# A change to a kernel

A Trainium2 kernel in raw Bass. Each change is traced through the code before it is run; then its result is given, and at the end why.

## The kernel

This version passes the check below. Parts that the changes do not touch are left out, as marked.

~~~python
# ... lines 1 to 3 stand in the diff
F32 = mybir.dt.float32
F32R = mybir.dt.float32r
BF16 = mybir.dt.bfloat16
U32 = mybir.dt.uint32
U16 = mybir.dt.uint16
I32 = mybir.dt.int32
F8 = mybir.dt.float8e4
ALU = mybir.AluOpType
ACT = mybir.ActivationFunctionType
AX = mybir.AxisListType
B, S, D = 8, 256, 128
T = B * S
P = 128
NT = T // P
CH = 512
NC = T // CH
TC = CH // P
BC = CH // S
H, HD = 16, 8
PAIRS = H // 2
# ... lines 24 to 29 stand in the diff
EPS = 1e-5
E = 8
# ... lines 32 to 35 left out
ONE_BF16 = 0x3F80
# ... lines 37 to 39 left out
SLOTS = (E - 1) * REGION + BLOCKS * P
ROW = D + 2
WCOLS = 2 * FF + MT * D + 2 * MT
# ... lines 43 to 48 stand in the diff
        self.engine, self.semaphore, self.n = engine, semaphore, 0
    def then(self, instruction):
        instruction.then_inc(self.semaphore, 1)
        self.n += 1
    def wait(self):
        self.engine.wait_ge(self.semaphore, self.n)
def flamingo(nc, a, out):
    ctx = ExitStack()
    with ctx:
        def sb(name, shape, dt=F32):
            return ctx.enter_context(nc.sbuf_tensor(name, shape, dt))
        def sem(name):
            return ctx.enter_context(nc.semaphore(name))
        x = sb("x", [P, NT, D])
        xn = sb("xn", [P, NT, D])
        xT = sb("xT", [P, T])
        ident = sb("ident", [P, P])
        identb = sb("identb", [P, P], BF16)
        stats = sb("stats", [P, NT, 6])
        meanvar = sb("meanvar", [P, NT, 2])
        rstd = sb("rstd", [P, NT])
        minus_half = sb("minus_half", [P, NT])
# ... lines 71 to 78 stand in the diff
        ew2 = sb("ew2", [P, 4, 3 * D])
        eb2 = sb("eb2", [P, 3 * D])
        choice_rows = sb("choice_rows", [P, 6])
        eb2_parts = sb("eb2_parts", [P, 2, 3 * D], BF16)
        eb2_rows = sb("eb2_rows", [P, 2, 3 * D], BF16)
        sw1 = sb("sw1", [P, 2, 96])
        sb1 = sb("sb1", [96, 1])
# ... lines 86 to 90 left out
        shared_w = sb("shared_w", [P, 4])
        iota24 = sb("iota24", [P, 24])
        fw1 = sb("fw1", [P, 2 * D])
        fb1 = sb("fb1", [P, 2])
# ... lines 95 to 100 stand in the diff
        ctxT = sa("ctxT", [P, T])
# ... lines 102 to 125 left out
        def sm(name, shape, dt=F32):
            return stage_b.enter_context(nc.sbuf_tensor(name, shape, dt))
        hidden = sm("hidden", [P, 2, 4, NC, CH])
        hidden_end = nc.sbuf_base
        chosen = sm("chosen", [P, 2, 4, NC, CH], F8)
        shared_h = sm("shared_h", [96, NC, CH])
        soft = sm("soft", [P, 3, 2, CH])
        v = sm("v", [P, NC, CH])
        weight = sm("weight", [P, 2, NC, CH])
        sig_g = sm("sig_g", [P, 3, CH])
        sig_a = sm("sig_a", [P, 3, CH])
        halt = sm("halt", [P, CH])
        unmasked = sm("unmasked", [P, 2, CH])
# ... lines 139 to 156 stand in the diff
            return stage_c.enter_context(nc.sbuf_tensor(name, shape, dt))
        ctxT2 = sc("ctxT2", [P, T])
        ctxm = sc("ctxm", [P, NT, D])
# ... lines 160 to 169 left out
        before, ones = route_b[:, 0:P], route_b[:, P:2 * P]
# ... lines 171 to 212 left out
        psum = ctx.enter_context(nc.psum_tensor("psum", [P, 8, CH], F32))
        bank = [psum[:, i, :] for i in range(8)]
# ... lines 215 to 217 left out
        slots = [("max", 0, 0), ("max", 0, 1)]
# ... lines 219 to 232 left out
        xn_ready = sem("xn_ready")
        xT_psum = sem("xT_psum")
        xT_ready = sem("xT_ready")
# ... lines 236 to 243 left out
        v_aug_ready = sem("v_aug_ready")
        s1_ready = sem("s1_ready")
        max_done = sem("max_done")
# ... lines 247 to 249 left out
        exp_done = sem("exp_done")
# ... lines 251 to 253 left out
        x1_ready = sem("x1_ready")
        dve_step = sem("dve_step")
        pool_step = sem("pool_step")
        out_done = sem("out_done")
# ... lines 258 to 264 stand in the diff
        gap_ready = sem("gap_ready")
        exp_gap_ready = sem("exp_gap_ready")
# ... lines 267 to 273 stand in the diff
        weight_ready = sem("weight_ready")
        hidden_psum = sem("hidden_psum")
        gelu_done = sem("gelu_done")
        masked_first = sem("masked_first")
        masked_second = sem("masked_second")
# ... lines 279 to 284 left out
        state_ready = sem("state_ready")
# ... lines 286 to 330 left out
        back_in = [sem(f"back_in{c}") for c in range(NC)]
# ... lines 332 to 338 stand in the diff
            return slice(c * CH, (c + 1) * CH)
        ROUTE_AT = (5, 7)
# ... lines 341 to 346 stand in the diff
        def _(sp):
            xv = a["x"].rearrange("(t p) f -> p t f", p=P)
            sp.dma_start(x[:, 0:TC, :], xv[:, 0:TC, :]).then_inc(x_in[0], 16)
            for dst, src in ((ident, a["ident"]), (wqT, a["wqT"]), (wkT, a["wkT"]), (wvT, a["wvT"])):
                sp.dma_start(dst[:], src).then_inc(consts_in, 16)
            sp.dma_start(ctxT[:], a["ctxT"]).then_inc(ctx_in, 16)
            for c in range(1, NC):
                sp.dma_start(x[:, c * TC:(c + 1) * TC, :], xv[:, c * TC:(c + 1) * TC, :]).then_inc(x_in[c], 16)
            for dst, src in ((rw1, "rw1"), (rw2, "rw2"), (rb1, "rb1"), (ew1, "ew1"), (eb1, "eb1"), (ew2, "ew2"), (eb2, "eb2"),
                             (choice_rows, "choice_rows"), (sw1, "sw1"), (sb1, "sb1"), (sw2, "sw2"), (sb2, "sb2"), (hw2, "hw2"),
                             (mu, "mu"), (iota24, "iota24"), (fw1, "fw1"), (fb1, "fb1"), (fw2, "fw2")):
                sp.dma_start(dst[:], a[src]).then_inc(weights_in, 16)
# ... lines 359 to 364 stand in the diff
                sp.wait_ge(parts_ready, c + 1)
                pc = parts[:, c]
                for s, r0, r1, lo in ((0, 0, 3, 0), (0, 3, 4, 2), (0, 4, 6, 1)):
                    sp.dma_start(stacked[s, :, r0:r1, chunk(c)], pc[:, s, lo:lo + r1 - r0, :]).then_inc(stacked_out[c], 16)
                for r0, r1, part in ((0, 3, 2), (3, 5, 1), (5, 6, 0)):
                    sp.dma_start(stacked[1, :, r0:r1, chunk(c)],
                                 pc[:, 1, part:part + 1, :].to_broadcast([P, r1 - r0, CH])).then_inc(stacked_out[c], 16)
            def stack_in(c):
                sp.wait_ge(stacked_out[c], 96)
                for h in range(2):
                    rows = slice(64 * h, 64 * h + ROWS)
# ... lines 376 to 399 left out
            for b in range(3, B):
# ... lines 401 to 408 stand in the diff
            sp.dma_start(ctxT2[:], a["ctxT"]).then_inc(ctx2_in, 16)
            cv = a["ctx"].rearrange("(t p) f -> p t f", p=P)
            for c in range(NC):
                sp.dma_start(ctxm[:, c * TC:(c + 1) * TC, :], cv[:, c * TC:(c + 1) * TC, :]).then_inc(ctx2_in, 16)
# ... lines 413 to 454 left out
        def _(pool):
# ... lines 456 to 476 left out
            def add_output_bias():
                pool.wait_ge(bo_gated, 1)
                pool.wait_ge(parts_ready, NC)
                for c in range(NC):
                    pool.wait_ge(xn_ready, c + 1)
                    xc = x[:, c * TC:(c + 1) * TC, :]
# ... lines 483 to 488 stand in the diff
                    steps.wait()
                    for k in range(2):
                        rows = choice_rows[:, 3 * k + i:3 * k + i + 1]
# ... lines 492 to 505 left out
            for b in range(B):
# ... lines 507 to 510 left out
                for s in range(2):
                    dst = v_aug[:, b % BC].rearrange("p k (g a j) c -> p (k g) a j c", a=2, j=4)
                    src = v_all[:, 2 * b:2 * b + 2].rearrange("p t (g a j) d -> p (t g) a j d", a=2, j=4)
                    nc.gpsimd.tensor_copy(dst[:, :, s, :, 16 * s:16 * s + HD], src[:, :, s]).then_inc(v_aug_ready, 1)
# ... lines 515 to 517 left out
                if b > BC and b % BC == 0:
# ... lines 519 to 540 stand in the diff
                pool.wait_ge(weighed, c + 1)
                pool.wait_ge(second_rows, c + 1)
                pool.wait_ge(xn_ready, 3 * NC + c + 1)
# ... lines 544 to 562 left out
        def _(act):
# ... lines 564 to 568 left out
            for c in range(NC):
                act.wait_ge(xT_psum, c + 1)
                nc.scalar.copy(xT[:, chunk(c)], bank[4 * (c % 2)][:]).then_inc(xT_ready, 1)
                act.wait_ge(qkv_psum, c + 1)
                for s in range(2):
                    if c >= 1:
                        act.wait_ge(qk_used, 2 * (c - 1) + s + 1)
# ... lines 576 to 581 stand in the diff
                    if b:
                        act.wait_ge(max_rows_in[h], 64 * b)
                    nc.scalar.copy(maxT[:, h, :], s2[n % 2].bitcast(BF16)[0:16, 0:S]).then_inc(exp_done, 1)
                else:
                    g = GROUPS * b + h // 4
                    if h % 4 == 0 and g >= 2:
# ... lines 588 to 623 stand in the diff
            def softplus(it, c):
# ... lines 625 to 631 left out
            def sigmoids(it, c):
                n = NC * it + c
                if n:
                    act.wait_ge(state_ready, n)
# ... lines 636 to 638 left out
                for i, (dst, bias) in enumerate(outs):
                    w = gate_use(it, c) + i
# ... lines 641 to 648 stand in the diff
                    sigmoids(it, c)
            for c in range(NC):
                for m in range(2):
# ... lines 652 to 654 left out
                    nc.scalar.activation(w2t[:, m, :], bank[m][:], ACT.Gelu, bias=fb1[:, m:m + 1]).then_inc(refine_h_ready, 1)
# ... lines 656 to 708 left out
        def _(dve):
            steps = Chain(dve, dve_step)
            def layer_norm_stats(c):
                for t in range(c * TC, (c + 1) * TC):
                    steps.then(nc.vector.bn_stats(stats[:, t, :], x[:, t, :]))
                steps.wait()
                for t in range(c * TC, (c + 1) * TC):
                    last = nc.vector.bn_aggr(meanvar[:, t, :], stats[:, t, :])
                last.then_inc(stats_ready, 1)
            def layer_norm_apply(c, n):
                dve.wait_ge(rstd_ready, n)
                for t in range(c * TC, (c + 1) * TC):
                    last = nc.vector.tensor_scalar(xn[:, t, :], x[:, t, :], meanvar[:, t, 0:1], rstd[:, t:t + 1],
                                                   ALU.subtract, ALU.mult)
                last.then_inc(xn_ready, 1)
# ... lines 724 to 798 left out
            for b in range(B):
                for p in range(PAIRS):
# ... lines 801 to 804 left out
                    if b > 1 and b % BC == 1:
# ... lines 806 to 863 stand in the diff
                    dve.wait_ge(soft_psum, u + 1)
                    nc.vector.tensor_scalar(soft[:, k, c % 2, :], bank[2 + u % 3][:], sb2[:, 1:2] if k == 0 else 0.0, CAP,
                                            ALU.add, ALU.min).then_inc(capped_ready, 1)
# ... lines 867 to 877 left out
# ... lines 878 to 883 stand in the diff
            def first_step(c):
                s = [soft[:, k, c % 2, :] for k in range(3)]
                t = [w1t[:, k, :] for k in range(3)]
# ... lines 887 to 912 left out
            def second_step(c):
# ... lines 914 to 935 left out
# ... lines 936 to 943 stand in the diff
# ... lines 944 to 1089 left out
        def _(pe):
# ... lines 1091 to 1151 left out
            def keep_busy(dst, times, first=False):
                for _ in range(times):
                    nc.tensor.matmul(dst, identb[:], parts[:, 0, 0, 0, 0:S], start=first, stop=False, skip_group_check=True)
            def project(b):
                pe.wait_ge(attn_ready, b + 1)
                for q in range(2):
                    for half in range(2):
# ... lines 1159 to 1164 stand in the diff
# ... lines 1165 to 1171 left out
            for b in range(B):
                for h in range(H):
# ... lines 1174 to 1178 left out
                    if h in PAIR_AFTER:
                        n = PAIRS * b + LEAD + PAIR_AFTER.index(h)
                        if n < B * PAIRS:
                            if n % (BC * PAIRS) == 0:
                                pe.wait_ge(stacks_in[n // (BC * PAIRS)], 64)
                            if b and h in FILL:
                                if h == 0 and b >= 2:
                                    pe.wait_ge(x1_ready, b - 1)
                                keep_busy(o[b % 2][:, S:2 * S], FILL[h])
                            scores_by_query(n // PAIRS, n % PAIRS)
                    if b == B - 2 and 8 <= h <= 12:
# ... lines 1190 to 1265 stand in the diff
                    return nc.tensor.matmul(dst, sw2[:, cols], shared_h[:, c, :], start=True, stop=True)
                nc.tensor.matmul(dst, eb2_rows[:, k - 1, cols], routeT[:, c, :], start=True, stop=False)
# ... lines 1268 to 1270 left out
            def soft_parts(it, c):
# ... lines 1272 to 1274 left out
                pe.wait_ge(masked_second, 4 * n + 4)
# ... lines 1276 to 1279 left out
                    controller(bank[2 + u % 3][:], k, 1, c).then_inc(soft_psum, 1)
# ... lines 1281 to 1286 stand in the diff
                    if i == 0:
                        last = nc.tensor.matmul(dst, hw2[:], shared_h[:, c, :], start=True, stop=True)
                    else:
# ... lines 1290 to 1297 stand in the diff
            pe.wait_ge(fb2_ready, 1)
            for c in range(NC):
                pe.wait_ge(state_ready, NC + c + 1)
# ... lines 1301 to 1313 left out
                last.then_inc(refined_psum, 1)
# ... lines 1315 to 1321 stand in the diff
            pe.wait_ge(refine_h_ready, 2 * NC)
            def rows_to_columns(c):
                pe.wait_ge(xn_ready, 3 * NC + c + 1)
                if c:
                    pe.wait_ge(xT_ready, 3 * NC + c)
# ... lines 1327 to 1339 left out
            def route_ranks(c):
# ... lines 1341 to 1344 left out
                at = RANK_AT + c * GR * E
# ... lines 1346 to 1447 left out
def lay_out(i, np):
    x = i["x"].reshape(T, D)
    context = i["ctx_1024"].reshape(T, D)
    wo = np.zeros((4, 2, 16, 2, D), np.float32)
    wo[:, :, :HD] = i["L0_xattn_Wo"].reshape(D, 2, 2, 4, HD).transpose(3, 2, 4, 1, 0)
# ... lines 1453 to 1459 stand in the diff
            choice_rows[32 * k + E * r:32 * k + E * r + E, 3 * k + r] = 1
# ... lines 1461 to 1467 stand in the diff
    sw2 = np.zeros((96, 3 * D), np.float32)
# ... lines 1469 to 1471 left out
    slots = np.zeros((SLOTS, ROW), np.float32)
# ... lines 1473 to 1478 left out
    route_b[:, P:] = ONE_BF16
    seen0 = np.ascontiguousarray(np.broadcast_to((REGION // P * e8).astype(np.float32).view(np.uint32) >> 16, (P, E))).astype(np.uint16)
# ... lines 1481 to 1487 stand in the diff
        "sw1": sw1, "sb1": np.concatenate([f["shared_b1"], f["halt_b1"]])[:, None], "sw2": sw2,
        "sb2": f["shared_b2"].reshape(3, P).T, "hw2": hw2, "hb2": f["halt_b2"], "mu": f["mu"][:, None],
        "shared_w": f["shared_weight"].reshape(1), "iota24": np.broadcast_to(np.tile(np.arange(E, dtype=np.float32), 3), (P, 24)),
# ... lines 1491 to 1525 left out
~~~

## The check

Each version is built for the chip and then run in the instruction-level simulator with its race detector on. The run must end, and the outputs must be finite and agree with the reference within bounds. A version can fail by a data race, a semaphore race, a deadlock, NaN or inf, wrong values, a read of memory that it has not written, or a refusal by the build. The simulator fills memory that was never written with NaN and refuses most reads of bytes that still belong to an earlier tile.

## Change 1, to the kernel above

~~~diff
--- before.py
+++ after.py
@@ -1,3 +1,4 @@
+import math
 from contextlib import ExitStack
 import concourse.bass as bass
 from concourse import mybir
@@ -24,6 +25,7 @@
 GROUPS = H // 4
 PAIR_AFTER = (0, 2, 4, 6, 8, 10, 12, 14)
 MAXIMA_AFTER = (1, 9)
+COPY_AFTER = (6, 7, 13)
 FILL = {0: 3, 2: 1, 4: 1, 6: 1, 8: 4, 10: 3, 12: 2}
 LEAD = PAIRS + 4
 ROWS = 6 * HD
@@ -43,6 +45,7 @@
 B1_AT, B2_AT, W3_AT = 2 * FF, 2 * FF + MT, 2 * FF + 2 * MT
 W_BUFS, X_BUFS = 4, 8
 AHEAD = 3
+L = NC - 1
 GR = 2 * TC
 class Chain:
     def __init__(self, engine, semaphore):
@@ -71,8 +74,8 @@
         gates = sb("gates", [P, 4])
         tg = sb("tg", [P, 4])
         rw1 = sb("rw1", [P, 32])
-        rw2 = sb("rw2", [32, E])
-        rb1 = sb("rb1", [32, 1])
+        rw2 = sb("rw2", [P, E])
+        rb1 = sb("rb1", [P, 1])
         rb2 = sb("rb2", [P, E])
         ew1 = sb("ew1", [P, 2, E * HID])
         eb1 = sb("eb1", [P, 4])
@@ -95,6 +98,9 @@
         fw2 = sb("fw2", [P, 2, D])
         iw = sb("iw", [P, D])
         fb2 = sb("fb2", [P, D])
+        choice_sel = sb("choice_sel", [P, 2, 4, P], BF16)
+        weight_sel = sb("weight_sel", [P, 2, P], BF16)
+        euler = sb("euler", [P, 8])
         stage_a = ctx.enter_context(ExitStack())
         def sa(name, shape, dt=F32):
             return stage_a.enter_context(nc.sbuf_tensor(name, shape, dt))
@@ -139,18 +145,15 @@
         routeT = sm("routeT", [P, NC, CH], BF16)
         w1t = sm("w1t", [P, 3, CH])
         w2t = sm("w2t", [P, 2, CH])
-        hf = hidden[:].rearrange("p k j c n -> p (k j c n)")
-        route = hf[:, 0:2048].rearrange("p (t n) -> p t n", n=P)
-        routeT32 = hf[:, 2048:4096].rearrange("p (c n) -> p c n", n=CH)
-        router_h = hf[0:32, 4096:6144].rearrange("p (c n) -> p c n", n=CH)
-        logits = hf[:, 6144:6272].rearrange("p (t n) -> p t n", n=E)
-        top = hf[:, 6272:6400].rearrange("p (t n) -> p t n", n=E)
-        top_at = hf[:, 6400:6528].rearrange("p (t n) -> p t n", n=E).bitcast(U32)
-        top_atf = hf[:, 6528:6560].rearrange("p (t n) -> p t n", n=2)
-        gap = hf[:, 6560:6576]
-        w_first = hf[:, 6576:6592]
-        choice_sel = hf[:, 6656:6656 + 512].bitcast(BF16).rearrange("p (k j n) -> p k j n", k=2, j=4)
-        weight_sel = hf[:, 7168:7168 + 256].rearrange("p (k n) -> p k n", k=2)
+        logits = sm("logits", [P, NT, E])
+        top = sm("top", [P, NT, E])
+        top_at = sm("top_at", [P, NT, E], U32)
+        top_atf = sm("top_atf", [P, NT, 2])
+        gap = sm("gap", [P, NT])
+        exp_gap = sm("exp_gap", [P, NT])
+        shares1 = sm("shares1", [P, NT, 2])
+        router_h = w1t[:, 0, :]
+        route = w1t[:, 1:3, :].rearrange("p a n -> p (a n)").bitcast(BF16).rearrange("p (t n) -> p t n", n=P)
         stage_b.close()
         stage_c = ExitStack()
         def sc(name, shape, dt=F32):
@@ -258,7 +261,7 @@
         weights_in = sem("weights_in")
         route_zero = sem("route_zero")
         eb2_ready = sem("eb2_ready")
-        selectors_in = sem("selectors_in")
+        logits_read = sem("logits_read")
         router_psum = sem("router_psum")
         router_h_ready = sem("router_h_ready")
         logits_psum = sem("logits_psum")
@@ -267,7 +270,7 @@
         route_ready = sem("route_ready")
         routeT_psum = sem("routeT_psum")
         routeT_ready = sem("routeT_ready")
-        routeT32_ready = sem("routeT32_ready")
+        chosen_odd_ready = sem("chosen_odd_ready")
         chosen_psum = sem("chosen_psum")
         chosen_ready = sem("chosen_ready")
         weight_psum = sem("weight_psum")
@@ -332,7 +335,7 @@
         added = sem("added")
         fb2_ready = sem("fb2_ready")
         N_CONSTS = 9
-        N_WEIGHTS = 23
+        N_WEIGHTS = 25
         N_SMALL2 = 8
         block = ctx.enter_context(nc.Block())
         def chunk(c):
@@ -341,6 +344,31 @@
         RANK_AT = NT * E
         TOTAL_AT = RANK_AT + NC * GR * E
         READS = tuple((step, c) for c in range(NC) for step in ("choose", "slots"))
+        routing = [("logits", 0, 0), ("logits", 2, 0), ("logits", 3, 0)]
+        for c in range(NC):
+            routing += [("routeT", c, 0)] + [("chosen", c, i) for i in range(8)] + [("weight", c, k) for k in range(2)]
+        def routing_bank(name, c, i=0):
+            if name == "logits" and c == 1:
+                return bank[4]
+            return bank[5 + routing.index((name, c, i)) % 3]
+        def by_scalar(c, i):
+            return c == 0 or i % 2 == 0
+        def last_read(name, c, i=0):
+            if name == "logits" and c == 1:
+                return exp_done, len(slots)
+            n = routing.index((name, c, i))
+            if n < 3:
+                return ((exp_done, len(slots)), (x1_ready, B - 1), (x1_ready, B))[n]
+            was, d, j = routing[n - 3]
+            if was == "logits":
+                return logits_read, d + 1
+            if was == "routeT":
+                return routeT_ready, d + 1
+            if was == "weight":
+                return weight_ready, 2 * d + j + 1
+            if by_scalar(d, j):
+                return chosen_ready, j + 1 if d == 0 else 8 + 4 * (d - 1) + j // 2 + 1
+            return chosen_odd_ready, 4 * (d - 1) + j // 2 + 1
         def gate_use(it, c):
             return (4 + 3 * it) * c + 4 * NC * it
         @block.sync
@@ -359,6 +387,8 @@
             for dst, src in ((rb2, "rb2"), (hb2, "hb2"), (iw, "iw"), (fb2, "fb2")):
                 sp.dma_start(dst[:], a[src].partition_broadcast(P)).then_inc(weights_in, 16)
             sp.dma_start(shared_w[:, 0:1], a["shared_w"].partition_broadcast(P)).then_inc(weights_in, 16)
+            sp.dma_start(choice_sel[:].bitcast(U16), a["choice_sel"]).then_inc(weights_in, 16)
+            sp.dma_start(weight_sel[:].bitcast(U16), a["weight_sel"]).then_inc(weights_in, 16)
             for h in range(2):
                 sp.dma_start(ks[64 * h + ROWS:64 * h + ROWS + 2, :, :].bitcast(U16), a["key_ones"].rearrange("r (p n) -> r p n", p=PAIRS)).then_inc(key_ones, 16)
             def stack_out(c):
@@ -401,8 +431,6 @@
                 place_maxima(b, 0)
                 place_maxima(b, 1)
             sp.wait_ge(x1_ready, B)
-            sp.dma_start(choice_sel.bitcast(U16), a["choice_sel"]).then_inc(selectors_in, 16)
-            sp.dma_start(weight_sel, a["weight_sel"]).then_inc(selectors_in, 16)
             sp.dma_start(sorted_x.rearrange("(a b) f -> a (b f)", a=16 * (SLOTS // P)),
                          a["slots"].rearrange("(a b) f -> a (b f)", a=16 * (SLOTS // P))).then_inc(slots_cleared, 16)
             sp.wait_ge(gate_psum, gate_use(1, NC))
@@ -483,6 +511,11 @@
                     nc.gpsimd.tensor_tensor(xc, xc, bo[:].rearrange("p (o f) -> p o f", o=1).to_broadcast([P, TC, D]), ALU.add).then_inc(xb_ready, 1)
             def scale_weights():
                 pool.wait_ge(weights_in, 16 * N_WEIGHTS)
+                nc.gpsimd.memset(route, 0.0).then_inc(route_zero, 1)
+                steps.then(nc.gpsimd.memset(euler[:, 0:4], math.e))
+                steps.then(nc.gpsimd.memset(euler[:, 4:8], 1.0 / math.e))
+                steps.wait()
+                steps.then(nc.gpsimd.tensor_tensor(shared_w[:, 1:2], euler[:, 4:5], shared_w[:, 0:1], ALU.pow))
                 for i in range(3):
                     part = eb2_parts[:, 0, :]
                     steps.then(nc.gpsimd.tensor_copy(part, eb2[:]))
@@ -519,22 +552,29 @@
                     rstd_of_chunk(1, b // BC - 2)
             rstd_of_chunk(1, NC - 2)
             rstd_of_chunk(1, NC - 1)
-            pool.wait_ge(xn_ready, 2 * NC)
-            nc.gpsimd.memset(route, 0.0).then_inc(route_zero, 1)
+            for c in range(NC):
+                pool.wait_ge(gap_ready, c + 1)
+                tc = slice(c * TC, (c + 1) * TC)
+                nc.gpsimd.tensor_tensor(exp_gap[:, tc], euler[:, 0:TC], gap[:, tc], ALU.pow).then_inc(exp_gap_ready, 1)
+            for c in range(NC):
+                pool.wait_ge(chosen_ready, 8 + 4 * c)
+                pool.wait_ge(chosen_odd_ready, 4 * c)
+                for j in range(4):
+                    pool.wait_ge(masked_first, 4 * c + j + 1)
+                    h1 = hidden[:, 1, j, c, :]
+                    nc.gpsimd.tensor_tensor(h1, h1, chosen[:, 1, j, c, :], ALU.mult).then_inc(masked_second, 1)
             for c in range(NC):
                 pool.wait_ge(xn_ready, NC + c + 1)
                 pool.wait_ge(xT_psum, NC + c + 1)
                 pool.wait_ge(fb2_ready, 1)
                 xc = xn[:, c * TC:(c + 1) * TC, :]
                 steps.then(nc.gpsimd.tensor_tensor(xc, xc, fb2[:].rearrange("p (o f) -> p o f", o=1).to_broadcast([P, TC, D]), ALU.add))
-            pool.wait_ge(chosen_ready, 16)
-            for it in range(2):
-                for c in range(NC):
-                    n = it * NC + c
-                    for j in range(4):
-                        e = 4 * n + j
-                        pool.wait_ge(gelu_done, 5 * n + j + 1)
-                        nc.gpsimd.tensor_tensor(hidden[:, 1, j, c, :], unmasked[:, e % 2, :], chosen[:, 1, j, c, :], ALU.mult).then_inc(masked_second, 1)
+            for c in range(NC):
+                n = NC + c
+                for j in range(4):
+                    e = 4 * n + j
+                    pool.wait_ge(gelu_done, 5 * n + j + 1)
+                    nc.gpsimd.tensor_tensor(hidden[:, 1, j, c, :], unmasked[:, e % 2, :], chosen[:, 1, j, c, :], ALU.mult).then_inc(masked_second, 1)
             rstd_of(2)
             def send_rows(c, groups):
                 pool.wait_ge(slots_ready, c + 1)
@@ -576,6 +616,10 @@
                     ps = bank[4 * (c % 2) + 1 + s]
                     nc.scalar.activation(qk[:, s, :], ps[:], ACT.Identity, bias=qk_bias[:, s:s + 1]).then_inc(qk_high, 1)
                     nc.scalar.activation(parts[:, c, s, 2, :], ps[:], ACT.Identity, bias=qk_bias[:, s:s + 1]).then_inc(qk_high, 1)
+            def copy_columns(c):
+                act.wait_ge(xT_psum, NC + c + 1)
+                act.wait_ge(v_aug_ready, 4 * (c + 1))
+                nc.scalar.copy(xT[:, chunk(c)], bank[min(c, 2)][:]).then_inc(xT_ready, 1)
             for n, (what, b, h) in enumerate(slots):
                 act.wait_ge(s2_ready, n + 1)
                 if what == "max":
@@ -588,36 +632,55 @@
                         act.wait_ge(pv_done, g - 1)
                     nc.scalar.activation(probs[:, g % 2, h % 4, :, :], s2[n % 2].rearrange("p (k q) -> p k q", k=2), ACT.Exp,
                                          scale=float(HD) ** -0.5).then_inc(exp_done, 1)
+                    if b == B - 1 and h in COPY_AFTER:
+                        copy_columns(COPY_AFTER.index(h))
             act.wait_ge(weights_in, 16 * N_WEIGHTS)
-            for c in range(NC):
-                act.wait_ge(xT_psum, NC + c + 1)
-                nc.scalar.copy(xT[:, chunk(c)], bank[c][:]).then_inc(xT_ready, 1)
-            act.wait_ge(x1_ready, B)
-            for c in range(NC):
-                act.wait_ge(router_psum, c + 1)
-                nc.scalar.activation(router_h[:, c, :], bank[4 + c % 2][0:32, :], ACT.Gelu, bias=rb1[:, 0:1]).then_inc(router_h_ready, 1)
-            nc.scalar.activation(shared_w[:, 1:2], shared_w[:, 0:1], ACT.Exp, scale=-1.0)
-            act.wait_ge(gap_ready, 1)
-            nc.scalar.activation(w_first, gap, ACT.Exp).then_inc(exp_gap_ready, 1)
-            for c in range(NC):
-                act.wait_ge(routeT32_ready, c + 1)
-                nc.scalar.copy(routeT[:, c, :], routeT32[:, c, :]).then_inc(routeT_ready, 1)
-            for n in range(0, 8 * NC, 2):
-                k, j, c = n % 8 // 4, n % 4, n // 8
-                act.wait_ge(chosen_psum, n + 1)
-                nc.scalar.activation(chosen[:, k, j, c, :], bank[4 + n % 4][:], ACT.Copy, saturate=False).then_inc(chosen_ready, 1)
-            for n in range(2 * NC):
-                act.wait_ge(weight_psum, n + 1)
-                nc.scalar.copy(weight[:, n % 2, n // 2, :], bank[n % 4][:]).then_inc(weight_ready, 1)
             steps = Chain(act, act_step)
-            def gelus(it, c):
-                n = NC * it + c
+            def first_gelu(c, j):
+                m = 5 * c + j
+                act.wait_ge(hidden_psum, m + 1)
+                if j < 4:
+                    nc.scalar.activation(hidden[:, 1, j, c, :], bank[m % 2][:], ACT.Gelu, bias=eb1[:, j:j + 1]).then_inc(gelu_done, 1)
+                else:
+                    nc.scalar.activation(shared_h[:, c, :], bank[m % 2][0:96, :], ACT.Gelu, bias=sb1[:, 0:1]).then_inc(gelu_done, 1)
+            def router_gelu(rows, n):
+                act.wait_ge(router_psum, n)
+                nc.scalar.activation(router_h[rows, :], bank[3][rows, :], ACT.Gelu, bias=rb1[rows, 0:1]).then_inc(router_h_ready, 1)
+            def copy_route(c):
+                act.wait_ge(routeT_psum, c + 1)
+                nc.scalar.copy(routeT[:, c, :], routing_bank("routeT", c).bitcast(BF16)[:, 0:CH]).then_inc(routeT_ready, 1)
+            def keep_choice(c, i):
+                act.wait_ge(chosen_psum, 8 * c + i + 1)
+                nc.scalar.activation(chosen[:, i // 4, i % 4, c, :], routing_bank("chosen", c, i), ACT.Copy, saturate=False).then_inc(chosen_ready, 1)
+            def keep_weights(c):
+                for k in range(2):
+                    act.wait_ge(weight_psum, 2 * c + k + 1)
+                    nc.scalar.copy(weight[:, k, c, :], routing_bank("weight", c, k)).then_inc(weight_ready, 1)
+            router_gelu(slice(0, 32 * L), L)
+            for j in range(5):
+                first_gelu(0, j)
+            first_gelu(1, 0)
+            first_gelu(1, 1)
+            copy_columns(L)
+            first_gelu(1, 2)
+            router_gelu(slice(32 * L, P), NC)
+            first_gelu(1, 3)
+            first_gelu(1, 4)
+            for c in range(NC):
+                copy_route(c)
+                for i in range(8):
+                    if by_scalar(c, i):
+                        keep_choice(c, i)
+                    if c + 2 < NC and i < 5:
+                        first_gelu(c + 2, i)
+                keep_weights(c)
+            def gelus(c):
+                n = NC + c
                 for j in range(4):
                     e = 4 * n + j
                     act.wait_ge(hidden_psum, 5 * n + j + 1)
-                    if e >= 2:
-                        act.wait_ge(masked_first, e - 1)
-                        act.wait_ge(masked_second, e - 1)
+                    act.wait_ge(masked_first, e - 1)
+                    act.wait_ge(masked_second, e - 1)
                     nc.scalar.activation(unmasked[:, e % 2, :], bank[(5 * n + j) % 2][:], ACT.Gelu, bias=eb1[:, j:j + 1]).then_inc(gelu_done, 1)
                 act.wait_ge(hidden_psum, 5 * n + 5)
                 nc.scalar.activation(shared_h[:, c, :], bank[(5 * n + 4) % 2][0:96, :], ACT.Gelu, bias=sb1[:, 0:1]).then_inc(gelu_done, 1)
@@ -641,8 +704,9 @@
                     act.wait_ge(gate_psum, w + 1)
                     nc.scalar.activation(dst[:] if i == 0 else dst, bank[5 + w % 3][:], ACT.Sigmoid, bias=bias).then_inc(sigmoid_done, 1)
             for it in range(2):
-                for c in range(NC):
-                    gelus(it, c)
+                if it:
+                    for c in range(NC):
+                        gelus(c)
                 for c in range(NC):
                     nc.scalar.preload_act_table_set("natural_log_exp_and_others")
                     softplus(it, c)
@@ -806,58 +870,88 @@
                         if p == 3:
                             dve.wait_ge(x1_ready, b - 1)
                             layer_norm_stats(b // BC - 1)
-                        if p == 6:
+                        if p == (4 if b == B - 1 else 6):
                             layer_norm_apply(b // BC - 1, NC + b // BC)
                     maxima_of(PAIRS * b + LEAD + p)
             normalise(B - 1)
             residual(B - 1)
+            def choose_experts(c):
+                tc = slice(c * TC, (c + 1) * TC)
+                dve.wait_ge(logits_psum, c + 1)
+                nc.vector.tensor_tensor(logits[:, tc, :], routing_bank("logits", c)[:, 0:TC * E].rearrange("p (t e) -> p t e", e=E),
+                                        rb2[:].rearrange("p (o e) -> p o e", o=1).to_broadcast([P, TC, E]), ALU.add).then_inc(logits_read, 1)
+                dve.wait_ge(logits_read, c + 1)
+                for t in range(c * TC, (c + 1) * TC):
+                    steps.then(nc.vector.max(top[:, t, :], logits[:, t, :]))
+                steps.wait()
+                nc.vector.tensor_tensor(gap[:, tc], top[:, tc, 1], top[:, tc, 0], ALU.subtract).then_inc(gap_ready, 1)
+                for t in range(c * TC, (c + 1) * TC):
+                    steps.then(nc.vector.max_index(top_at[:, t, :], top[:, t, :], logits[:, t, :]))
+                steps.wait()
+                steps.then(nc.vector.tensor_copy(top_atf[:, tc, :], top_at[:, tc, 0:2]))
+                steps.wait()
+                for k in range(2):
+                    steps.then(nc.vector.tensor_tensor(route[:, tc, 32 * k:32 * k + 24],
+                                                       iota24[:].rearrange("p (o e) -> p o e", o=1).to_broadcast([P, TC, 24]),
+                                                       top_atf[:, tc, k:k + 1].to_broadcast([P, TC, 24]), ALU.is_equal))
+            def weigh_choices(c):
+                tc = slice(c * TC, (c + 1) * TC)
+                sh = shares1[:, tc, :]
+                dve.wait_ge(exp_gap_ready, c + 1)
+                steps.then(nc.vector.tensor_scalar(gap[:, tc], exp_gap[:, tc], 1.0, None, ALU.add))
+                steps.wait()
+                steps.then(nc.vector.reciprocal(gap[:, tc], gap[:, tc]))
+                steps.wait()
+                steps.then(nc.vector.tensor_scalar(sh[:, :, 0], gap[:, tc], shared_w[:, 3:4], None, ALU.mult))
+                steps.wait()
+                steps.then(nc.vector.tensor_tensor(sh[:, :, 1], sh[:, :, 0], exp_gap[:, tc], ALU.mult))
+                steps.wait()
+                for r in range(3):
+                    part = route[:, tc, 64 + r:P:32]
+                    last = nc.vector.tensor_copy(part, sh)
+                    if r == 2:
+                        last.then_inc(route_ready, 1)
+                        break
+                    steps.then(last)
+                    steps.wait()
+                    steps.then(nc.vector.tensor_tensor(sh, sh, part, ALU.subtract))
+                    steps.wait()
             dve.wait_ge(x1_ready, B)
-            layer_norm_stats(NC - 1)
-            layer_norm_apply(NC - 1, 2 * NC)
-            dve.wait_ge(logits_psum, 1)
+            layer_norm_stats(L)
             dve.wait_ge(weights_in, 16 * N_WEIGHTS)
-            steps.then(nc.vector.tensor_tensor(logits, bank[6][:, 0:NT * E].rearrange("p (t e) -> p t e", e=E),
-                                               rb2[:].rearrange("p (o e) -> p o e", o=1).to_broadcast([P, NT, E]), ALU.add))
-            steps.wait()
-            for t in range(NT):
-                steps.then(nc.vector.max(top[:, t, :], logits[:, t, :]))
-            steps.wait()
-            for t in range(NT):
-                steps.then(nc.vector.max_index(top_at[:, t, :], top[:, t, :], logits[:, t, :]))
-            nc.vector.tensor_tensor(gap, top[:, :, 1], top[:, :, 0], ALU.subtract).then_inc(gap_ready, 1)
-            steps.wait()
-            steps.then(nc.vector.tensor_copy(top_atf, top_at[:, :, 0:2]))
-            steps.wait()
+            dve.wait_ge(eb2_ready, 1)
             dve.wait_ge(route_zero, 1)
-            for k in range(2):
-                nc.vector.tensor_tensor(route[:, :, 32 * k:32 * k + 24], iota24[:].rearrange("p (o e) -> p o e", o=1).to_broadcast([P, NT, 24]),
-                                        top_atf[:, :, k:k + 1].to_broadcast([P, NT, 24]), ALU.is_equal)
-            dve.wait_ge(exp_gap_ready, 1)
             steps.then(nc.vector.tensor_scalar(shared_w[:, 2:3], shared_w[:, 1:2], 1.0, None, ALU.add))
-            steps.then(nc.vector.tensor_scalar(gap, w_first, 1.0, None, ALU.add))
             steps.wait()
             steps.then(nc.vector.reciprocal(shared_w[:, 2:3], shared_w[:, 2:3]))
-            steps.then(nc.vector.reciprocal(gap, gap))
             steps.wait()
             steps.then(nc.vector.tensor_tensor(shared_w[:, 3:4], shared_w[:, 2:3], shared_w[:, 1:2], ALU.mult))
-            steps.wait()
-            steps.then(nc.vector.tensor_scalar(route[:, :, 64], gap, shared_w[:, 3:4], None, ALU.mult))
-            steps.wait()
-            nc.vector.tensor_tensor(route[:, :, 96], route[:, :, 64], w_first, ALU.mult).then_inc(route_ready, 1)
-            for c in range(NC):
-                dve.wait_ge(routeT_psum, c + 1)
-                nc.vector.tensor_copy(routeT32[:, c, :], bank[c][:]).then_inc(routeT32_ready, 1)
-            for n in range(1, 8 * NC, 2):
-                k, j, c = n % 8 // 4, n % 4, n // 8
-                dve.wait_ge(chosen_psum, n + 1)
-                nc.vector.tensor_copy(chosen[:, k, j, c, :], bank[4 + n % 4][:], saturate=False).then_inc(routeT32_ready, 1)
-            dve.wait_ge(chosen_ready, 4 * NC)
-            dve.wait_ge(weight_psum, 2 * NC)
+            choose_experts(0)
+            layer_norm_apply(L, 2 * NC)
+            choose_experts(1)
+            weigh_choices(0)
+            choose_experts(2)
+            weigh_choices(1)
+            choose_experts(L)
+            weigh_choices(2)
+            weigh_choices(L)
             def mask_first(it, c):
+                if not it:
+                    dve.wait_ge(chosen_ready, 8 + 4 * c)
+                    dve.wait_ge(chosen_odd_ready, 4 * c)
                 for j in range(4):
                     e = 4 * (NC * it + c) + j
                     dve.wait_ge(gelu_done, 5 * (NC * it + c) + j + 1)
-                    nc.vector.tensor_tensor(hidden[:, 0, j, c, :], unmasked[:, e % 2, :], chosen[:, 0, j, c, :], ALU.mult).then_inc(masked_first, 1)
+                    src = unmasked[:, e % 2, :] if it else hidden[:, 1, j, c, :]
+                    nc.vector.tensor_tensor(hidden[:, 0, j, c, :], src, chosen[:, 0, j, c, :], ALU.mult).then_inc(masked_first, 1)
+            def keep_odd_choices(c):
+                for i in range(1, 8, 2):
+                    dve.wait_ge(chosen_psum, 8 * c + i + 1)
+                    nc.vector.tensor_copy(chosen[:, i // 4, i % 4, c, :], routing_bank("chosen", c, i), saturate=False).then_inc(chosen_odd_ready, 1)
+            mask_first(0, 0)
+            for c in range(1, NC):
+                keep_odd_choices(c)
+                mask_first(0, c)
             def softplus(it, c):
                 def capped(k):
                     u = 3 * (NC * it + c) + k
@@ -878,6 +972,7 @@
             def scale_first(c):
                 s = [soft[:, k, c % 2, :] for k in range(3)]
                 dve.wait_ge(soft_done, 3 * c + 3)
+                dve.wait_ge(weight_ready, 2 * c + 2)
                 steps.then(nc.vector.tensor_scalar(s[0], s[0], shared_w[:, 2:3], None, ALU.mult))
                 steps.then(nc.vector.tensor_tensor(s[1], s[1], weight[:, 0, c, :], ALU.mult))
                 steps.then(nc.vector.tensor_tensor(s[2], s[2], weight[:, 1, c, :], ALU.mult))
@@ -936,8 +1031,9 @@
                 steps.wait()
                 nc.vector.tensor_tensor(xc, xc, t[0], ALU.add).then_inc(state_ready, 1)
             for it in range(2):
-                for c in range(NC):
-                    mask_first(it, c)
+                if it:
+                    for c in range(NC):
+                        mask_first(it, c)
                 for c in range(NC):
                     softplus(it, c)
                     (scale_second if it else scale_first)(c)
@@ -1159,6 +1255,16 @@
                         last = nc.tensor.matmul(o[b % 2][:, q * D:(q + 1) * D], attnT[:, b % 2, half, q * P:(q + 1) * P], wo[:, half, :],
                                                 start=(half == 0), stop=(half == 1))
                 last.then_inc(y_psum, 1)
+            def transpose_chunk(c, norm, at):
+                pe.wait_ge(xn_ready, NC * norm + c + 1)
+                for t in range(TC):
+                    last = nc.tensor.transpose(bank[at][:, t * P:(t + 1) * P], xn[:, c * TC + t, :], ident[:])
+                last.then_inc(xT_psum, 1)
+            def router(c):
+                if c == 0:
+                    pe.wait_ge(weights_in, 16 * N_WEIGHTS)
+                pe.wait_ge(xT_ready, NC + c + 1)
+                nc.tensor.matmul(bank[3][32 * c:32 * c + 32, :], rw1[:], xT[:, chunk(c)], start=True, stop=True).then_inc(router_psum, 1)
             pe.wait_ge(qk_high, 4 * NC)
             pe.wait_ge(v_ready, NC)
             pe.wait_ge(stacks_in[0], 64)
@@ -1190,76 +1296,92 @@
                         keep_busy(o[b % 2][:, S:2 * S], 1)
                     if b == B - 1:
                         if h == 0:
+                            pe.wait_ge(x1_ready, b - 1)
                             pe.wait_ge(max_done, PAIRS * B)
-                        keep_busy(bank[0][:, 0:S], 1, True)
+                        if h <= 12:
+                            keep_busy(o[b % 2][:, S:2 * S], 1)
+                        if h == 4:
+                            transpose_chunk(0, 1, 0)
+                            transpose_chunk(1, 1, 1)
+                        if h == 10:
+                            router(0)
+                            router(1)
+                        if h == 12:
+                            transpose_chunk(2, 1, 2)
+                        if h == 15:
+                            router(2)
                     if h % 4 == 1 and h > 4:
                         weigh_values(b, h // 4 - 1)
                     if h == 8 and b > 0:
                         project(b - 1)
             weigh_values(B - 1, GROUPS - 1)
-            def transpose_chunk(c, norm, first):
-                pe.wait_ge(xn_ready, NC * norm + c + 1)
+            def hidden_unit(it, c, j):
+                m = 5 * (NC * it + c) + j
+                if m == 0:
+                    pe.wait_ge(xT_ready, NC + 2)
+                if m >= 2:
+                    pe.wait_ge(gelu_done, m - 1)
+                if j < 4:
+                    w, dst = ew1[:, :, j * P:(j + 1) * P], bank[m % 2][:]
+                else:
+                    w, dst = sw1, bank[m % 2][0:96, :]
+                last = nc.tensor.matmul(dst, w[:, 0, :], xT[:, chunk(c)], start=True, stop=not it)
+                if it:
+                    last = nc.tensor.matmul(dst, w[:, 1, :], v[:, c, :], start=False, stop=True)
+                last.then_inc(hidden_psum, 1)
+            def router_logits(c):
+                pe.wait_ge(*last_read("logits", c))
                 for t in range(TC):
-                    last = nc.tensor.transpose(bank[first + c][:, t * P:(t + 1) * P], xn[:, c * TC + t, :], ident[:])
-                last.then_inc(xT_psum, 1)
-            pe.wait_ge(max_done, PAIRS * B)
-            for c in range(NC - 1):
-                transpose_chunk(c, 1, 0)
+                    last = nc.tensor.matmul(routing_bank("logits", c)[:, t * E:(t + 1) * E], router_h[32 * c:32 * c + 32, t * P:(t + 1) * P],
+                                            rw2[32 * c:32 * c + 32, :], start=True, stop=True)
+                last.then_inc(logits_psum, 1)
+            def transpose_route(c):
+                pe.wait_ge(route_ready, c + 1)
+                pe.wait_ge(*last_read("routeT", c))
+                dst = routing_bank("routeT", c).bitcast(BF16)
+                for t in range(TC):
+                    last = nc.tensor.transpose(dst[:, t * P:(t + 1) * P], route[:, c * TC + t, :], identb[:])
+                last.then_inc(routeT_psum, 1)
+            def spread_choice(c, i):
+                pe.wait_ge(*last_read("chosen", c, i))
+                nc.tensor.matmul(routing_bank("chosen", c, i), choice_sel[:, i // 4, i % 4, :], routeT[:, c, :],
+                                 start=True, stop=True).then_inc(chosen_psum, 1)
+            def spread_weights(c):
+                for k in range(2):
+                    pe.wait_ge(*last_read("weight", c, k))
+                    nc.tensor.matmul(routing_bank("weight", c, k), weight_sel[:, k, :], routeT[:, c, :],
+                                     start=True, stop=True).then_inc(weight_psum, 1)
+            for j in range(3):
+                hidden_unit(0, 0, j)
             project(B - 1)
-            pe.wait_ge(weights_in, 16 * N_WEIGHTS)
-            pe.wait_ge(x1_ready, B)
-            transpose_chunk(NC - 1, 1, 0)
-            for c in range(NC):
-                pe.wait_ge(xT_ready, NC + c + 1)
-                if c >= 2:
-                    pe.wait_ge(router_h_ready, c - 1)
-                nc.tensor.matmul(bank[4 + c % 2][0:32, :], rw1[:], xT[:, chunk(c)], start=True, stop=True).then_inc(router_psum, 1)
-            for c in range(NC):
-                pe.wait_ge(router_h_ready, c + 1)
-                for t in range(TC):
-                    n = c * TC + t
-                    last = nc.tensor.matmul(bank[6][:, n * E:(n + 1) * E], router_h[:, c, t * P:(t + 1) * P], rw2[:], start=True, stop=True)
-            last.then_inc(logits_psum, 1)
-            pe.wait_ge(route_ready, 1)
-            pe.wait_ge(selectors_in, 32)
-            for c in range(NC):
-                for t in range(TC):
-                    last = nc.tensor.transpose(bank[c][:, t * P:(t + 1) * P], route[:, c * TC + t, :], ident[:])
-                last.then_inc(routeT_psum, 1)
-            for n in range(8 * NC):
-                k, j, c = n % 8 // 4, n % 4, n // 8
+            pe.wait_ge(router_h_ready, 1)
+            for c in range(L):
+                router_logits(c)
+            hidden_unit(0, 0, 3)
+            hidden_unit(0, 0, 4)
+            hidden_unit(0, 1, 0)
+            hidden_unit(0, 1, 1)
+            pe.wait_ge(xT_ready, NC + L)
+            transpose_chunk(L, 1, 2)
+            hidden_unit(0, 1, 2)
+            router(L)
+            hidden_unit(0, 1, 3)
+            pe.wait_ge(router_h_ready, 2)
+            router_logits(L)
+            hidden_unit(0, 1, 4)
+            for c in range(NC):
+                transpose_route(c)
                 pe.wait_ge(routeT_ready, c + 1)
-                if n >= 4 and n % 2 == 0:
-                    pe.wait_ge(chosen_ready, n // 2 - 1)
-                if n >= 4 and n % 2 == 1:
-                    pe.wait_ge(routeT32_ready, NC + n // 2 - 1)
-                nc.tensor.matmul(bank[4 + n % 4][:], choice_sel[:, k, j, :], routeT[:, c, :], start=True, stop=True).then_inc(chosen_psum, 1)
-            pe.wait_ge(routeT_ready, NC)
-            pe.wait_ge(routeT32_ready, NC)
-            for n in range(2 * NC):
-                if n >= 4:
-                    pe.wait_ge(weight_ready, n - 3)
-                nc.tensor.matmul(bank[n % 4][:], weight_sel[:, n % 2, :], routeT32[:, n // 2, :], start=True, stop=True).then_inc(weight_psum, 1)
-            pe.wait_ge(weight_ready, 2 * NC)
-            pe.wait_ge(chosen_ready, 4 * NC)
-            pe.wait_ge(routeT32_ready, NC + 4 * NC)
+                for i in range(8):
+                    spread_choice(c, i)
+                    if c + 2 < NC and i < 5:
+                        hidden_unit(0, c + 2, i)
+                spread_weights(c)
             pe.wait_ge(eb2_ready, 1)
             def hidden_units(it, c):
-                n = NC * it + c
-                if it:
-                    pe.wait_ge(state_ready, c + 1)
+                pe.wait_ge(state_ready, c + 1)
                 for j in range(5):
-                    m = 5 * n + j
-                    if m >= 2:
-                        pe.wait_ge(gelu_done, m - 1)
-                    if j < 4:
-                        w, dst = ew1[:, :, j * P:(j + 1) * P], bank[m % 2][:]
-                    else:
-                        w, dst = sw1, bank[m % 2][0:96, :]
-                    last = nc.tensor.matmul(dst, w[:, 0, :], xT[:, chunk(c)], start=True, stop=not it)
-                    if it:
-                        last = nc.tensor.matmul(dst, w[:, 1, :], v[:, c, :], start=False, stop=True)
-                    last.then_inc(hidden_psum, 1)
+                    hidden_unit(it, c, j)
             def controller(dst, k, part, c):
                 cols = slice(part * D, (part + 1) * D)
                 if k == 0:
@@ -1281,6 +1403,9 @@
             def gate_parts(it, c):
                 for i in range(7 if it else 4):
                     w = gate_use(it, c) + i
+                    if w == 0:
+                        pe.wait_ge(weight_ready, 2 * NC)
+                        pe.wait_ge(chosen_odd_ready, 4 * L)
                     if w >= 3:
                         pe.wait_ge(sigmoid_done, w - 2)
                     dst = bank[5 + w % 3][:]
@@ -1290,8 +1415,9 @@
                         last = controller(dst, (i - 1) % 3, 2 if i < 4 else 0, c)
                     last.then_inc(gate_psum, 1)
             for it in range(2):
-                for c in range(NC):
-                    hidden_units(it, c)
+                if it:
+                    for c in range(NC):
+                        hidden_units(it, c)
                 for c in range(NC):
                     soft_parts(it, c)
                     gate_parts(it, c)
@@ -1315,7 +1441,7 @@
             pe.wait_ge(soft_done, 6 * NC)
             pe.wait_ge(sigmoid_done, gate_use(1, NC))
             for c in range(NC):
-                transpose_chunk(c, 2, 4)
+                transpose_chunk(c, 2, 4 + c)
             pe.wait_ge(xT_ready, 3 * NC)
             pe.wait_ge(ctx2_in, 16 * (NC + 1))
             pe.wait_ge(x2_ready, NC)
@@ -1453,7 +1579,7 @@
     f = {k[len("L0_ffn_"):]: v for k, v in i.items() if k.startswith("L0_ffn_")}
     choice_rows = np.zeros((P, 6), np.float32)
     choice_sel = np.zeros((P, 2, 4, P), np.uint16)
-    weight_sel = np.zeros((P, 2, P), np.float32)
+    weight_sel = np.zeros((P, 2, P), np.uint16)
     eb2 = np.zeros((P, 3 * D), np.float32)
     for k in range(2):
         for r in range(3):
@@ -1461,7 +1587,7 @@
             eb2[32 * k + E * r:32 * k + E * r + E] = f["expert_b2"]
         for e in range(E):
             choice_sel[32 * k + e, k, e // 2, HID * (e % 2):HID * (e % 2) + HID] = ONE_BF16
-        weight_sel[64 + 32 * k, k] = 1
+        weight_sel[64 + 32 * k:67 + 32 * k, k] = ONE_BF16
     sw1 = np.zeros((P, 2, 96), np.float32)
     sw1[:, :, :HID] = f["shared_w1"].reshape(2, P, HID).transpose(1, 0, 2)
     sw1[:, 0, HID:] = f["halt_w1"]
@@ -1481,7 +1607,7 @@
     home = (np.arange(2, dtype=np.uint32)[None, None, :] * T + np.arange(NT, dtype=np.uint32)[None, :, None] * P
             + np.arange(P, dtype=np.uint32)[:, None, None]).reshape(P, 2 * NT, 1)
     return {
-        "rw1": f["router_w1"], "rw2": f["router_w2"], "rb1": f["router_b1"][:, None], "rb2": f["router_b2"],
+        "rw1": f["router_w1"], "rw2": np.tile(f["router_w2"], (4, 1)), "rb1": np.tile(f["router_b1"], 4)[:, None], "rb2": f["router_b2"],
         "ew1": f["expert_w1"].transpose(1, 0, 2).reshape(2, P, E * HID).transpose(1, 0, 2),
         "eb1": f["expert_b1"].reshape(4, P).T, "ew2": f["expert_w2"].reshape(4, P, 3 * D).transpose(1, 0, 2),
         "eb2": eb2, "choice_rows": choice_rows, "choice_sel": choice_sel, "weight_sel": weight_sel,
~~~

### Trace

1. Diff inventory.
- Constants: `COPY_AFTER`, `L = 3`.
- SBUF: `rw2`/`rb1` grow to 128 partitions. `choice_sel`, `weight_sel` and `euler` are permanent. Routing buffers leave `hidden`; `route` and `router_h` alias `w1t`.
- Semaphores: `logits_read` and `chosen_odd_ready` replace `selectors_in` and `routeT32_ready`. `N_WEIGHTS` becomes 25.
- Helpers: `routing_bank` rotates banks 5 to 7, and `last_read` names the releasing semaphore.
- SP: selectors load earlier.
- Pool: early `route` memset, pow, exp of the gap, in-place masking.
- ACT: column copies inside the exp loop, first gelus straight into `hidden[:, 1]`.
- DVE: per-chunk choice and weights, odd copies.
- PE: transposes and router inside the last batch, interleaved hidden units.
- Host: tiled `rw2`/`rb1`, bf16 `weight_sel` with three rows.

2. DMA count. The list loop holds 18, the broadcasts 4, `shared_w` 1, the selectors 2, so 25. This matches `N_WEIGHTS`, and the waits use 400.

3. Space. In stage b: hidden 65536, chosen 16384, shared_h 8192, soft 12288, v 8192, weight 16384, sig_g and sig_a 12288, halt 2048, unmasked 4096, routeT 4096, w1t 6144, w2t 4096, new small tensors 512+512+512+128+64+64+128 = 1920. The sum is 161664. The permanent tensors come to about 49.7 KB, taking lines 86 to 90 as sw2, sb2, hw2, hb2 and mu. The total is about 211400 against about 212800. It fits by roughly 1.4 KB, with some alignment padding possible. The margin is thin, and part of it rests on unprinted sizes.

4. Views. `w1t[:, 1:3, :]` is 1024 fp32, hence 2048 bf16, which is 16 x 128 = `NT*P`. `router_h` is `w1t[:, 0, :]`, disjoint from it. Both die before `first_step` rewrites `w1t`: `scale_first` has `dve.wait_ge(weight_ready, 2 * c + 2)`, and weights follow the route transposes on PE.

5. Does the early memset of `route`, or the first gelus, hit live stage a data? `w1t` starts 149504 bytes into the stage; `hidden[:, 1, 0, 0, :]` starts 32768 in. ACT may write the latter before `x1_ready` reaches 8, since `hidden_unit(0, 0, 0..2)` precede `project(B - 1)`. The stage a layout is in lines 102 to 125, left out. No printed line shows an overlap and none excludes one, so this stays a residual risk.

6. Last-batch banks. At h=0 PE waits `x1_ready` 6 and `max_done` 64. Banks 0 and 1 take chunks 0 and 1 at h=4, bank 3 takes router rows at h=10, bank 2 takes chunk 2 at h=12. ACT copies after exps 6, 7 and 13. `router(0)` and `router(1)` need `xT_ready` 6, given after exp 7; `router(2)` at h=15 needs 7, given after exp 13. Neither copy needs a later PE score, so no cycle forms. Chunk 2 needs `xn_ready` 7: DVE takes statistics at p=3 and applies at p=4 of b=7, and Pool's `rstd_of_chunk(1, NC - 2)` sits right after its batch loop. It closes.

7. Router tiles. `router(c)` writes quadrant c of bank 3. The Trainium skill's PSUM page confines a first matmul's clearing to the quadrants written, so chunk 3 leaves 0 to 2 intact. `router_logits(c)` reads row tile 32c; banks are 5, 4, 6 and 7, so no two row tiles share one. Partition 96 is an allowed start, and `rw2` is tiled four times.

8. ACT against PE before routing. ACT: router rows 0..95, gelu(0, 0..4), (1,0), (1,1), copy chunk 3, (1,2), router rows 96..127, (1,3), (1,4). PE: (0,0..2), project, logits 0..2, (0,3), (0,4), (1,0), (1,1), transpose chunk 3, (1,2), `router(L)`, (1,3), logits 3, (1,4). `hidden_unit(0, 1, 3)` has m=8 and waits `gelu_done` 7, which is gelu(1,1). Chunk 3 needs `xn_ready` 8; DVE gives it after `choose_experts(0)`, which needs only `logits_psum` 1. Bank 2 is freed by `xT_ready` 7. No cycle.

9. Routing rotation. n=3 `routeT 0` uses bank 5 after `logits_read` 1; n=4 uses bank 6 after 3; n=5 uses bank 7 after 4. `routeT 1` is n=14 and follows chosen (0,7), so `chosen_ready` 8. `chosen(1,0)` n=15 follows weight (0,0), so `weight_ready` 1. Last weight (3,1) is n=46 and follows n=43, chosen (3,7), giving `chosen_odd_ready` 4*2+3+1 = 12. That is the twelfth odd copy. Counts agree.

10. DVE against ACT in routing. `mask_first(0, 0)` waits `chosen_ready` 8 and gelus 1 to 4. `keep_odd_choices(1)` follows; `mask_first(0, 2)` needs gelus 11 to 14, which ACT runs inside c=0. ACT's weights (1, *) wait on PE spreads released by DVE odd copies, and those copies wait only on chunk 0. Chunk 3's gelus run in ACT's c=1. No cycle.

11. Could Pool overwrite `hidden[:, 1]` while DVE reads it? `pool.wait_ge(masked_first, 4 * c + j + 1)` closes that. In the second pass the hidden units wait on `state_ready`, which comes after the first pass's readers.

12. Gap and shares. DVE signals `gap_ready` after a waited max; Pool raises e to it; DVE rewrites `gap` only after `exp_gap_ready`. Every dependent pair on `sh` has a `steps.wait()`, including the copy and subtract of each r, and earlier `is_equal` writes are covered by the cumulative count. The third copy carries `route_ready`. Columns 64+r and 96+r match `weight_sel` rows 64..66 and 96..98; three bf16 parts restore nearly fp32. Choice columns stay below 56, and `route` was zeroed before, with `route_zero` waited.

13. `shared_w[:, 1:2]` is (1/e)^w, equal to the former exp(-w). DVE waits `eb2_ready`, which by its use follows `scale_weights`; the increment itself is left out. Bf16 transposes use `identb`, a bf16 input and a bf16 PSUM view, in even dense runs, which the skill's PSUM page says land at their own addresses.

14. Later banks. `gate_parts` at w=0 waits `weight_ready` 8 and `chosen_odd_ready` 12, closing banks 5 to 7. The final transposes use `4 + c`, the same banks as before.

15. No fault is met in the printed lines. The riskiest new access is ACT's early gelu into `hidden[:, 1]` and Pool's early memset of `route` over stage a's area, with thin SBUF space second. For the printed handoffs, the in-place mask closes on the `masked_first` wait. The forecast leans to a pass.

Verdict before the run: it passes the check (chance of passing: 69 in 100).

### Result

The version passed the check. It also gave the right result on a Trainium2 chip.

## Why change 1 passed

A near version failed with a data race:

~~~text
PsumBankConflict: PSUM bank conflict (core 0): PE WRITE(psum) and the earlier PE WRITE(psum) both use PSUM bank 5, partitions 0-31, and nothing orders them: the earlier instruction is PE instruction #1017 and engine PE is only synchronized with PE instructions through #1007. PSUM collision: two Tensor Engine matmuls from different row tiles (stationary operands at SBUF partitions 0 and 32, tiling mode 32x128) write the same PSUM bank quadrant (partitions 0-127 and 0-127) without ordering. The PE array runs different row tiles of one tiling mode concurrently; on trn2 this is NRT error 1004 (PSUM_COLLISION) at 4 or more fp32 columns per matmul and silently wrong sums at 1-2 columns.
[cut]
~~~

From that version to this one (the hunks that bear on the fault; 2 others are left out):

~~~diff
--- before.py
+++ after.py
@@ -345,12 +345,16 @@
         TOTAL_AT = RANK_AT + NC * GR * E
         READS = tuple((step, c) for c in range(NC) for step in ("choose", "slots"))
-        routing = [("logits", 0, 0), ("logits", L, 0)]
+        routing = [("logits", 0, 0), ("logits", 2, 0), ("logits", 3, 0)]
         for c in range(NC):
             routing += [("routeT", c, 0)] + [("chosen", c, i) for i in range(8)] + [("weight", c, k) for k in range(2)]
         def routing_bank(name, c, i=0):
+            if name == "logits" and c == 1:
+                return bank[4]
             return bank[5 + routing.index((name, c, i)) % 3]
         def by_scalar(c, i):
             return c == 0 or i % 2 == 0
         def last_read(name, c, i=0):
+            if name == "logits" and c == 1:
+                return exp_done, len(slots)
             n = routing.index((name, c, i))
             if n < 3:
@@ -358,5 +362,5 @@
             was, d, j = routing[n - 3]
             if was == "logits":
-                return logits_read, L if d == 0 else NC
+                return logits_read, d + 1
             if was == "routeT":
                 return routeT_ready, d + 1
@@ -874,7 +878,6 @@
             def choose_experts(c):
                 tc = slice(c * TC, (c + 1) * TC)
-                dve.wait_ge(logits_psum, 1 if c < L else 2)
-                nc.vector.tensor_tensor(logits[:, tc, :],
-                                        routing_bank("logits", 0 if c < L else L)[:, c * TC * E:(c + 1) * TC * E].rearrange("p (t e) -> p t e", e=E),
+                dve.wait_ge(logits_psum, c + 1)
+                nc.vector.tensor_tensor(logits[:, tc, :], routing_bank("logits", c)[:, 0:TC * E].rearrange("p (t e) -> p t e", e=E),
                                         rb2[:].rearrange("p (o e) -> p o e", o=1).to_broadcast([P, TC, E]), ALU.add).then_inc(logits_read, 1)
                 dve.wait_ge(logits_read, c + 1)
@@ -1327,12 +1330,9 @@
                     last = nc.tensor.matmul(dst, w[:, 1, :], v[:, c, :], start=False, stop=True)
                 last.then_inc(hidden_psum, 1)
-            def router_logits(first, chunks):
-                pe.wait_ge(*last_read("logits", first))
-                dst = routing_bank("logits", first)
-                for c in chunks:
-                    for t in range(TC):
-                        n = c * TC + t
-                        last = nc.tensor.matmul(dst[:, n * E:(n + 1) * E], router_h[32 * c:32 * c + 32, t * P:(t + 1) * P],
-                                                rw2[32 * c:32 * c + 32, :], start=True, stop=True)
+            def router_logits(c):
+                pe.wait_ge(*last_read("logits", c))
+                for t in range(TC):
+                    last = nc.tensor.matmul(routing_bank("logits", c)[:, t * E:(t + 1) * E], router_h[32 * c:32 * c + 32, t * P:(t + 1) * P],
+                                            rw2[32 * c:32 * c + 32, :], start=True, stop=True)
                 last.then_inc(logits_psum, 1)
             def transpose_route(c):
@@ -1356,5 +1356,6 @@
             project(B - 1)
             pe.wait_ge(router_h_ready, 1)
-            router_logits(0, range(L))
+            for c in range(L):
+                router_logits(c)
             hidden_unit(0, 0, 3)
             hidden_unit(0, 0, 4)
@@ -1367,5 +1368,5 @@
             hidden_unit(0, 1, 3)
             pe.wait_ge(router_h_ready, 2)
-            router_logits(L, (L,))
+            router_logits(L)
             hidden_unit(0, 1, 4)
             for c in range(NC):
~~~

The easiest place to break was the router's second product. `router_h[32 * c:32 * c + 32, t * P:(t + 1) * P]` puts each chunk's stationary operand at partition 32c, so chunks 0 to 3 run in four row tiles of TensorE, and PE issues chunks 0, 1 and 2 with no reader between them.

The rule comes from the Trainium skill's PSUM page and from the message: writes from different row tiles of one tiling mode into one bank and quadrant must be ordered, and issuing them from one queue does not do that. Disjoint columns do not help.

The near version called `router_logits(0, range(L))` with one `dst`, bank 5, at columns `n * E`. Its message names bank 5 and operands at partitions 0 and 32. That fits chunks 0 and 1; #1017 is likely a chunk 0 matmul, and the other instruction's id is not printed.

Here `routing_bank("logits", c)` gives bank 5 to chunk 0, bank 4 to chunk 1 by `return bank[4]`, bank 6 to chunk 2 and bank 7 to chunk 3. The four `t` matmuls inside one bank share a row tile. Each matmul writes 8 columns, which is in the range (4 or more) for which the message gives NRT error 1004. The near version on a chip: not run.

The routing rotation's reuse of banks 5 to 7 is ordered too: `return logits_read, d + 1` makes PE wait for DVE's read of that chunk.

The trace in hindsight. The forecast was right. Step 7 decided it: banks 5, 4, 6 and 7, one row tile each.

Step 9 is false in "n=43, chosen (3,7), giving `chosen_odd_ready`": n=43 is chosen (3,6), read by ACT, so the wait is `chosen_ready` 8+8+3+1 = 20. Chosen (3,7) is n=44.

Step 8 is incomplete rather than false in "needs only `logits_psum` 1": that is the one wait of `choose_experts(0)` on another engine, but DVE's queue first waits `weights_in` 400, `eb2_ready` and `route_zero`, and `layer_norm_apply(L, 2 * NC)` waits `rstd_ready` 8.

Step 4 reaches a true conclusion on too weak a reason: `weight_ready` 2 before the first `first_step` covers only chunk 0's route transposes. The other chunks are covered because DVE's queue has by then passed `keep_odd_choices(L)`, whose last wait is `chosen_psum` 32, and PE issues all route transposes before that spread.

Step 10 is false in "wait only on chunk 0": the copies for chunk 1 wait `chosen_psum` 10, 12, 14 and 16.

Steps 3, 5 and 13 rested on left-out lines; the pass settles the space, and shows no overlap fault or race there in the simulator.

To carry over. When a change packs several small-K matmuls at SBUF partitions 0, 32, 64 and 96, list the PSUM bank and quadrant each row tile writes, and between row tiles of one tiling mode require separate banks or quadrants, or a wait or an explicit drain, even for disjoint columns.
